# A change to a kernel

A Trainium2 kernel in raw Bass. Each change is traced through the code before it is run; then its result is given, and at the end why.

## The inputs

From the reference program:

~~~python
kernel_name = 'mk_cond_resid_d4_seqx_r8_5b4a4c'
~~~

The reference program's inputs, by name, type and shape:

~~~text
x: float32 [8, 128, 512]
itok_B_0_15: int32 [8]
itok_B_0_7: int32 [8]
itok_B_0_4: int32 [8]
itok_B_2_6: int32 [8]
L0_cond_weight: float32 [16, 512, 512]
L1_cond_W: float32 [512, 512]
L1_cond_Wr: float32 [8, 512]
L1_cond_A: float32 [8, 16, 512]
L1_cond_B: float32 [8, 512, 16]
L2_cond_weight: float32 [512, 512]
L2_cond_bias: float32 [512]
L2_cond_lora_A: float32 [5, 512, 32]
L2_cond_lora_B: float32 [512, 32]
L3_cond_W_gate: float32 [1376, 512]
L3_cond_W_up: float32 [1376, 512]
L3_cond_W_down: float32 [512, 1376]
L3_cond_A_gate: float32 [1, 16, 16, 512]
L3_cond_B_gate: float32 [1, 16, 1376, 16]
L3_cond_A_up: float32 [1, 16, 16, 512]
L3_cond_B_up: float32 [1, 16, 1376, 16]
L3_cond_A_down: float32 [1, 16, 16, 1376]
L3_cond_B_down: float32 [1, 16, 512, 16]
~~~

## The kernel

This version passes the check below. Parts that the changes do not touch are left out, as marked.

~~~python
from contextlib import ExitStack
import concourse.bass as bass
from concourse import mybir
F32 = mybir.dt.float32
F32R = mybir.dt.float32r
I32 = mybir.dt.int32
U32 = mybir.dt.uint32
ALU = mybir.AluOpType
ACT = mybir.ActivationFunctionType
AX_X = mybir.AxisListType.X
P = 128
B, S, D = 8, 128, 512
C = D // P
T = B * S
H = 2
HB = B // H
HT = T // H
# ... lines 18 to 21 left out
RG = 2 * R
FC = 11
LANG_BIAS = 5.0
SCALING1 = 2.0
SCALING = 0.5
BANK = 512
KC = C - 1
# ... lines 29 to 34 stand in the diff
    with ctx:
        base = (nc.sbuf_base + 31) // 32 * 32
        def at(name, off, shape, dt=F32):
            return nc.alloc_sbuf_tensor_at(name, [P, *shape], dt, offset=base + off)
        KB = 1024
        o_xf, o_xb, o_act = 0, 16 * KB, 48 * KB
        o_xa = o_act
# ... lines 42 to 44 left out
        o_wgu = 136 * KB
        o_raw = o_wgu + 16 * KB
        o_slot2 = o_raw + 16 * KB
        o_bst = o_slot2 + 8 * KB
        o_tp = o_bst + 8 * KB
        o_ad = o_tp + 8 * KB
        o_misc = o_ad + 11 * KB
        x_f = at("x_f", o_xf, [B, C, S])
        xa = at("xa", o_xa, [2, C, T], F32R)
        xb = at("xb", o_xb, [2, C, T], F32R)
# ... lines 55 to 69 left out
        a2_hl = at("a2_hl", o_ad, [B, C, 2, R2], F32R)
        b2_raw = at("b2_raw", o_bst + 5 * KB, [D])
        b2_st = at("b2_st", o_slot2, [D], F32R)
        uv = at("uv", o_w0 + 16 * KB, [T], F32R)
# ... lines 74 to 93 stand in the diff
            for k in shape:
                n *= k
            t = at(name, m[0], shape, dt)
# ... lines 97 to 107 stand in the diff
        lo_rows16 = own("lo_rows16", [1])
# ... lines 109 to 114 stand in the diff
        logits = own("logits", [HB, E])
        top_v = own("top_v", [HB, 8])
        top_i = own("top_i", [HB, 8], U32)
# ... lines 118 to 123 left out
        bank = [ctx.enter_context(nc.psum_tensor(f"bank{i}", [P, BANK], F32)) for i in range(8)]
        def sem(name):
            return ctx.enter_context(nc.semaphore(name))
        x_in = [sem(f"x_in{b}") for b in range(B)]
        w0c_in = [sem(f"w0c_in{c}") for c in range(C)]
        w0_in = [[sem(f"w0_in{i}_{k}") for k in range(KC)] for i in range(W0_RING)]
        aw1_in, b1_in, lang_in = sem("aw1_in"), sem("b1_in"), sem("lang_in")
# ... lines 131 to 137 stand in the diff
        out_sent = sem("out_sent")
        const_step, ident_ready, masks_ready, iota_ready = (sem(n) for n in (
            "const_step", "ident_ready", "masks_ready", "iota_ready"))
        t3_zeroed, td_zeroed = sem("t3_zeroed"), sem("td_zeroed")
        td_sel_step, td_banks_zeroed = sem("td_sel_step"), sem("td_banks_zeroed")
        x0_hi, x0_lo, aw1_split = sem("x0_hi"), sem("x0_lo"), sem("aw1_split")
        w0_raw_used, l0_tm, l0_tr = sem("w0_raw_used"), sem("l0_tm"), sem("l0_tr")
        l1_tm, l1_tr = sem("l1_tm"), sem("l1_tr")
# ... lines 146 to 151 stand in the diff
        w12_hi, gap_exp, hg_hi = sem("w12_hi"), sem("gap_exp"), sem("hg_hi")
        x_hi, t2_hi, t3_copied, t3_hi = sem("x_hi"), sem("t2_hi"), sem("t3_copied"), sem("t3_hi")
# ... lines 154 to 160 stand in the diff
            "w12_lo", "router_step", "gap_ready", "h_gated_ready"))
        hg_lo, x_sum, x_lo = sem("hg_lo"), sem("x_sum"), sem("x_lo")
# ... lines 163 to 169 stand in the diff
            return 8 * (l - 1) + C * h + o
        def thin1_bank(h, j):
            return bank[4 + j if h == 0 else j]
# ... lines 173 to 193 left out
        def t3_block(h, g, par):
            rows = slice(64 * par, 64 * par + 64)
# ... lines 196 to 204 stand in the diff
            src = bank[2 + h][rows, 0:2 * S].rearrange("p (q s) -> p q s", s=S)
            return dst[:, :, par], src
        DOWN_PIECES = [(o, slice(h * HT, (h + 1) * HT)) for h in range(H) for o in range(C)][:-1]
        DOWN_PIECES += [(C - 1, slice(first, first + 2 * S)) for first in (T - 4 * S, T - 2 * S)]
# ... lines 209 to 217 stand in the diff
            def ids_of(src, last):
                _, ids = nc.values_load_multi_w_load_instructions(
                    src[0:1, 0:B], engines=[mybir.EngineType.SP], min_val=0, max_val=last,
# ... lines 221 to 244 left out
            for o in range(C):
                sp.dma_start(w1_raw[:, o], w1[:, o]).then_inc(w1_in[o], 16)
            sp.dma_start(b1_raw[:], b1).then_inc(b1_in, 16)
            sp.wait_ge(w0_raw_used, 6)
            sp.wait_ge(w0_lo, KC * 6)
            sp.dma_start(w2_raw[:], w2).then_inc(w2_in, 16)
            for b in range(B):
# ... lines 252 to 286 stand in the diff
            for i, (o, cols) in enumerate(DOWN_PIECES):
                sp.wait_ge(x3_sum, i + 1)
                sp.dma_start(out[o, :, cols].rearrange("p (b s) -> p b s", s=S), x_f_tokens(o, cols)).then_inc(out_sent, 16)
            sp.wait_ge(out_sent, 16 * len(DOWN_PIECES))
        @block.gpsimd
        def _(pool):
# ... lines 293 to 298 left out
            for b in range(1, B):
# ... lines 300 to 303 left out
                pool.tensor_tensor(xa[:, 1, 1:C, cols], x_f[:, b, 1:C],
                                   xa[:, 0, 1:C, cols].bitcast(F32), ALU.subtract).then_inc(x0_lo, 1)
                if b == 2:
                    pool.wait_ge(aw1_in, 16)
                    pool.tensor_copy(aw1_hl[:, :, 0], aw1_raw[:]).then_inc(aw1_split, 1)
                    pool.wait_ge(aw1_split, 1)
                    pool.tensor_tensor(aw1_hl[:, :, 1], aw1_raw[:], aw1_hl[:, :, 0].bitcast(F32),
# ... lines 311 to 316 stand in the diff
            for g in range(2):
                for j in range(HB):
                    rows = slice(32 * j, 32 * j + 32)
                    first = 64 * (j % 2)
# ... lines 321 to 330 stand in the diff
                pool.tensor_copy(td_sel[rows, j // 2, first:first + 64],
                                 sel_raw[rows, 3 * P:3 * P + 64]).then_inc(td_sel_step, 1)
# ... lines 333 to 338 stand in the diff
            def high(dst, src):
                return act.activation(dst, src, ACT.Copy)
            def split_hi(name):
                s, n = split_source[name]
                act.wait_ge(s, n)
                raw, hi, _ = split_views(name)
                high(hi, raw).then_inc(w12_hi, 1)
# ... lines 346 to 398 left out
            def t2_uv_high(h):
                act.wait_ge(l2_tm, h + 1)
                high(uv[0:2 * R2, h * HT:(h + 1) * HT], bank[h][0:2 * R2]).then_inc(t2_uv_hi, 1)
# ... lines 402 to 414 stand in the diff
            t2_high(0)
# ... lines 416 to 424 stand in the diff
                act.wait_ge(l3_tm, h + 1)
                high(t3_sb[:, h], bank[h][:, 0:S]).then_inc(t3_copied, 1)
            def t3_high(h):
                act.wait_ge(t3_done, h + 1)
                act.wait_ge(t3_zeroed, 1)
# ... lines 430 to 447 stand in the diff
            def td_high(h):
                act.wait_ge(td_done, h + 1)
                act.wait_ge(td_zeroed, 1)
                for par in range(2):
# ... lines 452 to 485 stand in the diff
            def low(dst, src, hi):
                return dve.tensor_tensor(dst, src, hi.bitcast(F32), ALU.subtract)
            def split_lo(name):
                raw, hi, lo = split_views(name)
# ... lines 490 to 576 left out
            def x_add(l, h, o):
                n = number(l, h, o)
                dst = x_f_tokens(o, slice(h * HT, (h + 1) * HT))
                dve.wait_ge(main_done, n + 1)
                if l == 1:
                    ins = dve.tensor_tensor(dst, by_batch(bank[4 + n % 4][:]), dst, ALU.add)
                else:
                    ins = dve.scalar_tensor_tensor(out=dst, in0=by_batch(bank[4 + n % 4][:]), scalar=bias_sb[:, o:o + 1],
                                                   in1=dst, op0=ALU.add, op1=ALU.add)
                ins.then_inc(x_sum, 1)
            def x_low(l, h, o):
                cols = slice(h * HT, (h + 1) * HT)
                xs = xa if l == 1 else xb
                dve.wait_ge(x_hi, number(l, h, o) + 1)
                low(by_batch(xs[:, 1, o, cols]), x_f_tokens(o, cols), by_batch(xs[:, 0, o, cols])).then_inc(x_lo, 1)
# ... lines 592 to 599 left out
            def residual(l, h, between):
                for o in range(C + 1):
                    if o < C:
                        x_add(l, h, o)
                    if o > 0:
                        x_low(l, h, o - 1)
                        if between:
                            split_lo(between.pop(0))
# ... lines 608 to 614 left out
            def t2_uv_low(h):
                cols = slice(h * HT, (h + 1) * HT)
                dve.wait_ge(t2_uv_hi, h + 1)
                low(uv[2 * R2:4 * R2, cols], bank[h][0:2 * R2], uv[0:2 * R2, cols]).then_inc(t2_uv_lo, 1)
            def t2_low(h):
                cols = slice(h * HT, (h + 1) * HT)
                dve.wait_ge(masks_ready, 1)
                dve.wait_ge(t2_hi, h + 1)
# ... lines 623 to 645 stand in the diff
                for i, (g, par) in enumerate(T3_BLOCKS):
                    dst, src = t3_block(h, g, par)
                    dve.wait_ge(t3_hi, 4 * h + i + 1)
# ... lines 649 to 674 stand in the diff
                for par in range(2):
                    dst, src = td_block(h, par)
                    dve.scalar_tensor_tensor(out=dst, in0=dst.bitcast(F32), scalar=hi_lo[64 * par:64 * par + 64, 0:1],
                                             in1=src, op0=ALU.mult, op1=ALU.add).then_inc(td_lo, 1)
            def x3_add(i):
                o, cols = DOWN_PIECES[i]
                dst = x_f_tokens(o, cols)
# ... lines 682 to 711 stand in the diff
                act_low(PIECES - C + k)
            for k in range(C, len(DOWN_PIECES)):
                x3_add(k)
        @block.tensor
        def _(pe):
            def transposes(dst, srcs):
                for k, src in enumerate(srcs):
                    ins = pe.transpose(dst[:, k * P:(k + 1) * P], src, ident[:])
# ... lines 720 to 770 left out
            def split_product(dst, w_hi, w_lo, x, h, start, stop, cols=None):
                if cols is None:
                    cols = slice(h * HT, (h + 1) * HT)
                pe.matmul(dst, w_hi, x[0][:, cols], start=start, stop=False)
                pe.matmul(dst, w_hi, x[1][:, cols], start=False, stop=False)
                return pe.matmul(dst, w_lo, x[0][:, cols], start=False, stop=stop)
# ... lines 777 to 845 left out
            def sum_ranks(h):
                pe.wait_ge(t3_copied, h + 1)
                if h == 1:
                    pe.wait_ge(t3_lo, 4)
                for g in range(2):
                    for q in range(2):
# ... lines 852 to 905 stand in the diff
                                        act_f[:, fc, b * S:(b + 1) * S], start=(fc == 0), stop=(fc == FC - 1))
                    if fc == FC - 1:
                        ins.then_inc(td_tm, 1)
            def down_main(i, first, end):
                f, tokens = act_piece(i)
# ... lines 911 to 917 stand in the diff
                o, cols = DOWN_PIECES[i]
                for first in range(cols.start, cols.stop, 2 * S):
                    pair_cols = slice(first, first + 2 * S)
                    dst = down_bank(o, cols)[:, first - cols.start:first - cols.start + 2 * S]
                    ins = pe.matmul(dst, bd_st[:, first // (2 * S), o * P:(o + 1) * P],
                                    td_st[:, pair_cols], start=False, stop=(pair_cols.stop == cols.stop))
                ins.then_inc(down_done, 1)
            def spread_ranks(h):
                pe.wait_ge(td_copied, h + 1)
                for q in range(2):
                    ins = pe.matmul(bank[2 + h][:, q * S:(q + 1) * S], td_sel[:, q], td_sb[:, h], start=True,
                                    stop=True)
                ins.then_inc(td_done, 1)
            pe.wait_ge(ad_in, 16 * B)
# ... lines 932 to 941 stand in the diff
                first, end = (0, C) if h == 0 else (C, len(DOWN_PIECES))
                if f < FC - 1:
                    down_main(i, first, end).then_inc(act_used, 1)
                else:
                    for k in range(first, end):
                        ins = down_main(i, k, k + 1)
# ... lines 948 to 954 stand in the diff
                    pe.wait_ge(td_sel_step, 1 + HB)
                    for half in range(H):
# ... lines 957 to 1015 left out
~~~

## The check

Each version is built for the chip and then run in the instruction-level simulator with its race detector on. The run must end, and the outputs must be finite and agree with the reference within bounds. A version can fail by a data race, a semaphore race, a deadlock, NaN or inf, wrong values, a read of memory that it has not written, or a refusal by the build. The simulator fills memory that was never written with NaN and refuses most reads of bytes that still belong to an earlier tile.

## Change 1, to the kernel above

~~~diff
--- before.py
+++ after.py
@@ -29,6 +29,8 @@
 WARM_UP = 9
 W0_RING = 3
 ACT_RING = 8
+PAIRS = FC // 2
+A11, A12, A22, S1, S2, S3, S4 = range(7)
 def bass_four_residual_layers(nc, xT, ids0, ids1, ids2, ids3, w0, w1, aw1, b1, w2, a2, b2, bias2,
                               wgu, agu, sel, bgu, wd, ad, bd, out):
     ctx = ExitStack()
@@ -74,20 +76,28 @@
         t2_st = at("t2_st", o_w0 + 12 * KB, [T], F32R)
         agu_raw = at("agu_raw", o_w0 + 8 * KB, [B, C, RG])
         t3_sb = at("t3_sb", o_w0, [H, S])
-        t3_sel = at("t3_sel", o_ad + 8 * KB, [2, 2, P])
+        t3_sel = at("t3_sel", o_act + 68 * KB, [2, 2, P])
         t3_st = at("t3_st", o_tp, [2, T], F32R)
-        bgu_raw = [at(f"bgu_raw{i}", o_raw + i * 4 * KB, [B // 2, 2, P]) for i in range(2)]
-        wgu_raw = [at(f"wgu_raw{i}", o_raw + (8 + i * 4) * KB, [C, 2, P]) for i in range(2)]
+        bgu_raw = [at(f"bgu_raw{i}", o_slot2 + (4 - 4 * i) * KB, [B // 2, 2, P]) for i in range(2)]
         bgu_st = [at(f"bgu_st{i}", o_bst + i * 4 * KB, [B // 2, 2, P], F32R) for i in range(2)]
-        wgu_hl = [at(f"wgu_hl{i}", o_wgu + i * 8 * KB, [2, C, 2, P], F32R) for i in range(2)]
-        act_f = at("act_f", o_act, [FC, T])
-        act_hl = [at(f"act_hl{i}", o_xb + i * 4 * KB, [2, HT], F32R) for i in range(ACT_RING)]
+        wgu_hl = at("wgu_hl", o_wgu, [2, C, 2, P], F32R)
+        wgu_raw = [at(f"wgu_raw{i}", o_raw + i * 4 * KB, [C, 2, P]) for i in range(4)]
+        xt = [at(f"xt{i}", o_xa + i * 8 * KB, [2, 2, HT], F32R) for i in range(3)]
+        tx = [at(f"tx{i}", o_act + (52 + 4 * i) * KB, [HB, 2, S]) for i in range(4)]
+        s_tmp = at("s_tmp", o_ad + 6 * KB, [4, 2, P])
+        part = [[at(f"part{g}_{k}", o_act + (72 + 8 * g + 2 * k) * KB, [HT]) for k in range(4)] for g in range(2)]
+        act_f = at("act_f", o_act + 24 * KB, [FC, T])
         ad_raw = at("ad_raw", o_ad, [B, FC, R])
-        td_st = at("td_st", o_slot2 + 4 * KB, [T], F32R)
-        td_sb = at("td_sb", o_wgu, [H, S])
+        td_st = at("td_st", o_act + 68 * KB, [T], F32R)
+        td_sb = at("td_sb", o_wgu + 12 * KB, [H, S])
         td_sel = at("td_sel", o_ad + 10 * KB, [2, P])
-        bd_raw = at("bd_raw", o_raw, [B // 2, D])
+        bd_raw = at("bd_raw", o_tp, [B // 2, D])
         bd_st = at("bd_st", o_bst, [B // 2, D], F32R)
+        wd_raw = at("wd_raw", o_raw, [C, FC, P])
+        wd_hl = at("wd_hl", o_xb, [FC, 2, C, P], F32R)
+        act_hl = [at(f"act_hl{i}", off, [2, HT], F32R) for i, off in enumerate(
+            [o_act + 12 * KB, o_act + 16 * KB, o_act + 20 * KB, o_wgu, o_wgu + 4 * KB, o_wgu + 8 * KB,
+             o_act + 72 * KB, o_act + 76 * KB])]
         m = [o_misc]
         def own(name, shape, dt=F32):
             n = 4
@@ -97,11 +107,7 @@
             m[0] += (n + 31) // 32 * 32
             return t
         ident = own("ident", [P])
-        wd_raw = [own(f"wd_raw{i}", [FC, P]) for i in range(3)]
-        wd_raw += wd_raw[0:1]
-        w1_raw = at("w1_raw", m[0] - 11 * KB, [C, C, P])
-        wd_hl = [at(f"wd_hl{o}", o_act + (44 + 11 * o) * KB, [2, FC, P], F32R) for o in range(C)]
-        sel_raw = at("sel_raw", o_slot2 + 5 * KB, [4 * P + 1])
+        sel_raw = at("sel_raw", o_tp, [4 * P + 1])
         sel_r = own("sel_r", [3, P], F32R)
         hi_lo = own("hi_lo", [1])
         bias_sb = own("bias_sb", [C])
@@ -109,6 +115,8 @@
         lang_i = own("lang_i", [B], I32)
         lang_f = own("lang_f", [B])
         iota_e = own("iota_e", [E])
+        w1_raw = at("w1_raw", m[0], [C, C, P])
+        wc = [at("wc_up", o_wgu, [2, 7, 2, P], F32R), own("wc_gate", [2, 7, 2, P], F32R)]
         assert base + m[0] <= nc.sbuf_usable_end, (base + m[0], nc.sbuf_usable_end)
         m[0] = o_wgu + 15 * KB
         lang_bias = own("lang_bias", [B, E])
@@ -131,7 +139,7 @@
         w1_in = [sem(f"w1_in{o}") for o in range(C)]
         w2_in, a2_in, b2_in, bias_in = sem("w2_in"), sem("a2_in"), sem("b2_in"), sem("bias_in")
         agu_in, sel_in = sem("agu_in"), sem("sel_in")
-        wgu_in = [sem(f"wgu_in{i}") for i in range(2)]
+        wgu_in = [sem(f"wgu_in{i}") for i in range(4)]
         bgu_in = [sem(f"bgu_in{i}") for i in range(2)]
         ad_in, bd_in = sem("ad_in"), sem("bd_in")
         wd_in = [sem(f"wd_in{o}") for o in range(C)]
@@ -146,6 +154,13 @@
         l2_tm, l3_tm, t2_done, t3_done = sem("l2_tm"), sem("l3_tm"), sem("t2_done"), sem("t3_done")
         main_done = sem("main_done")
         gate_done, up_done = sem("gate_done"), sem("up_done")
+        p1_done, p5_done, p6_done, p7_done = sem("p1_done"), sem("p5_done"), sem("p6_done"), sem("p7_done")
+        c11_ready, c12_ready, c21_ready, c22_ready = (sem(n) for n in (
+            "c11_ready", "c12_ready", "c21_ready", "c22_ready"))
+        part_copied, c_added = sem("part_copied"), sem("c_added")
+        xt_formed, xt_hi, xt_lo = sem("xt_formed"), sem("xt_hi"), sem("xt_lo")
+        s_formed, wc_hi, wc_lo = sem("s_formed"), sem("wc_hi"), sem("wc_lo")
+        wd_hi, wd_lo = sem("wd_hi"), sem("wd_lo")
         td_tm, td_done, down_done = sem("td_tm"), sem("td_done"), sem("down_done")
         act_used = sem("act_used")
         w0_hi, y0_copied, x1_hi = sem("w0_hi"), sem("y0_copied"), sem("x1_hi")
@@ -154,7 +169,7 @@
         t3_sel_step = sem("t3_sel_step")
         sel_copied, t2_uv_hi, td_copied = sem("sel_copied"), sem("t2_uv_hi"), sem("td_copied")
         wgu_hi, bgu_hi, silu_done, act_hi = sem("wgu_hi"), sem("bgu_hi"), sem("silu_done"), sem("act_hi")
-        down_hi, td_hi = sem("down_hi"), sem("td_hi")
+        bd_hi, td_hi = sem("bd_hi"), sem("td_hi")
         w0_lo, x1_sum, x1_lo = sem("w0_lo"), sem("x1_sum"), sem("x1_lo")
         ranks_summed = sem("ranks_summed")
         w12_lo, router_step, gap_ready, h_gated_ready = (sem(n) for n in (
@@ -163,7 +178,7 @@
         t2_lo, t3_lo = sem("t2_lo"), sem("t3_lo")
         t2_uv_lo, hi_lo_copied = sem("t2_uv_lo"), sem("hi_lo_copied")
         wgu_lo, bgu_ready, act_mul, act_lo = sem("wgu_lo"), sem("bgu_ready"), sem("act_mul"), sem("act_lo")
-        down_lo, td_lo, x3_sum = sem("down_lo"), sem("td_lo"), sem("x3_sum")
+        bd_ready, td_lo, x3_sum = sem("bd_ready"), sem("td_lo"), sem("x3_sum")
         def w0_landed(b):
             return 16 * (b // W0_RING + (b % W0_RING > 0))
         def number(l, h, o):
@@ -196,9 +211,6 @@
             dst = t3_st[rows, g, h * HT:(h + 1) * HT].rearrange("p (q b s) -> p q b s", b=2, s=S)
             src = bank[2 + g][rows, 0:2 * S].rearrange("p (q s) -> p q s", s=S)
             return dst[:, :, par], src
-        down_splits = {f"wd_{o}": (wd_in[o], 16, wd_raw[o], wd_hl[o]) for o in range(C)}
-        down_splits["bd"] = (bd_in, 16 * B, bd_raw, bd_st)
-        down_nth = {name: i + 1 for i, name in enumerate(down_splits)}
         def td_block(h, par):
             rows = slice(64 * par, 64 * par + 64)
             dst = td_st[rows, h * HT:(h + 1) * HT].rearrange("p (q b s) -> p q b s", b=2, s=S)
@@ -209,9 +221,33 @@
         def down_bank(o, cols):
             last = o == C - 1 and cols.start == T - 2 * S
             return bank[4 if last else (4 + o if cols.start < HT else o)][:, cols.start % HT:(cols.stop - 1) % HT + 1]
+        def chunks_of(n):
+            return 2 * (n // 2) + 1, 2 * (n // 2) + 2
+        def raw_slot(fc):
+            return 0 if fc == 0 else (fc - 1) % 4 ^ 2
+        def raw_uses(fc):
+            return [raw_slot(k) for k in range(fc + 1)].count(raw_slot(fc))
+        def bgu_count(n, i):
+            return 1 + 2 * n + i + 1
+        def c_place(k):
+            return k // 2, k % 2
+        def wc_views(n, part_of):
+            f1, f2 = chunks_of(n)
+            g, w = n % 2, wc[1 - n % 2]
+            if part_of == 0:
+                src, rows = wgu_raw[raw_slot(f1)][:, :, g].rearrange("p (k c) m -> p k c m", k=2), slice(A11, A12 + 1)
+            elif part_of == 1:
+                src, rows = s_tmp[:], slice(S1, S4 + 1)
+            else:
+                src, rows = wgu_raw[raw_slot(f2)][:, 2:C, g].unsqueeze(1), slice(A22, A22 + 1)
+            return src, w[:, 0, rows], w[:, 1, rows]
+        def xt_views(k):
+            hl = [xb[:, i, 0:2, HT:T] if k == 3 else xt[k][:, i] for i in range(2)]
+            return [v.rearrange("p c (b s) -> p b c s", s=S) for v in hl]
         def act_piece(i):
             return i % FC, slice(i // FC * HT, (i // FC + 1) * HT)
         PIECES = H * FC
+        C_PART = (0, 2, 3, 1)
         block = ctx.enter_context(nc.Block())
         @block.sync
         def _(sp):
@@ -252,35 +288,45 @@
                 sp.dma_start(a2_raw[:, b], a2[adapter2[b]]).then_inc(a2_in, 16)
             sp.dma_start(b2_raw[:], b2).then_inc(b2_in, 16)
             sp.dma_start(bias_sb[:], bias2).then_inc(bias_in, 16)
+            sp.wait_ge(l0_tm, 8)
+            sp.wait_ge(l0_tr, 8)
             sp.dma_start(sel_raw[:], sel).then_inc(sel_in, 16)
-            sp.wait_ge(l0_tm, 8)
             for b in range(B):
                 sp.dma_start(agu_raw[:, b], agu[adapter3[b]]).then_inc(agu_in, 16)
-            def load_gate_up(fc, slot):
-                sp.dma_start(wgu_raw[slot][:], wgu[fc]).then_inc(wgu_in[slot], 16)
+            def load_wgu(fc):
+                sp.dma_start(wgu_raw[raw_slot(fc)][:], wgu[fc]).then_inc(wgu_in[raw_slot(fc)], 16)
+            def load_bgu(fc):
                 for b in range(B):
                     rows = slice(64 * (b % 2), 64 * (b % 2) + 64)
-                    sp.dma_start(bgu_raw[slot][rows, b // 2], bgu[adapter3[b], fc]).then_inc(bgu_in[slot], 16)
+                    sp.dma_start(bgu_raw[fc % 2][rows, b // 2], bgu[adapter3[b], fc]).then_inc(bgu_in[fc % 2], 16)
             sp.wait_ge(w12_lo, nth["w2_3"])
-            load_gate_up(0, 0)
-            load_gate_up(1, 1)
+            load_wgu(0)
+            load_bgu(0)
+            load_wgu(1)
+            load_wgu(2)
             sp.wait_ge(l2_tm, 2)
             for b in range(B):
                 sp.dma_start(ad_raw[:, b], ad[adapter3[b]]).then_inc(ad_in, 16)
-            with sp.Fori(0, 4) as i:
-                for u in range(2):
-                    fc = 2 * i + 2 + u
-                    sp.wait_ge(wgu_lo, 2 * i + 1 + u)
-                    sp.wait_ge(bgu_ready, 2 * i + 1 + u)
-                    load_gate_up(fc, u)
-            sp.wait_ge(wgu_lo, FC - 2)
-            sp.wait_ge(bgu_ready, FC - 2)
-            load_gate_up(FC - 1, 0)
-            for o in range(3):
-                sp.dma_start(wd_raw[o][:], wd[o]).then_inc(wd_in[o], 16)
-            sp.wait_ge(down_lo, down_nth["wd_0"])
-            sp.dma_start(wd_raw[3][:], wd[3]).then_inc(wd_in[3], 16)
-            sp.wait_ge(bgu_ready, FC)
+            sp.wait_ge(wgu_lo, 1)
+            sp.wait_ge(bgu_ready, 1)
+            load_bgu(2)
+            sp.wait_ge(main_done, 16)
+            load_bgu(1)
+            load_wgu(3)
+            load_wgu(4)
+            for p in range(1, PAIRS):
+                sp.wait_ge(bgu_ready, bgu_count(2 * p - 1, 1))
+                load_bgu(2 * p + 1)
+                load_bgu(2 * p + 2)
+                if p + 1 < PAIRS:
+                    sp.wait_ge(wc_lo, 3 * 2 * p)
+                    load_wgu(2 * p + 3)
+                    load_wgu(2 * p + 4)
+            sp.wait_ge(bgu_ready, bgu_count(2 * PAIRS - 1, 1))
+            sp.wait_ge(wc_lo, 3 * 2 * PAIRS)
+            for o in range(C):
+                sp.dma_start(wd_raw[:, o], wd[o]).then_inc(wd_in[o], 16)
+            sp.wait_ge(c22_ready, 2 * PAIRS)
             for b in range(B):
                 rows = slice(64 * (b % 2), 64 * (b % 2) + 64)
                 sp.dma_start(bd_raw[rows, b // 2], bd[adapter3[b]]).then_inc(bd_in, 16)
@@ -311,6 +357,7 @@
                                        ALU.subtract).then_inc(aw1_split, 1)
             pool.wait_ge(l0_tr, B)
             pool.wait_ge(w12_lo, nth["a2"])
+            pool.wait_ge(main_done, 8)
             pool.memset(t3_sel[:], 0.0).then_inc(t3_sel_step, 1)
             pool.wait_ge(t3_sel_step, 1)
             pool.wait_ge(sel_in, 16)
@@ -321,10 +368,8 @@
                     pool.tensor_copy(t3_sel[rows, g, j // 2, first:first + 64],
                                      sel_raw[rows, g * P:g * P + 64]).then_inc(t3_sel_step, 1)
                 pool.wait_ge(t3_sel_step, 1 + HB * (g + 1))
-            pool.memset(t3_st[:].bitcast(F32), 0.0).then_inc(t3_zeroed, 1)
             pool.memset(td_sel[:], 0.0).then_inc(td_sel_step, 1)
             pool.wait_ge(td_sel_step, 1)
-            pool.wait_ge(sel_in, 16)
             for j in range(HB):
                 rows = slice(32 * j, 32 * j + 32)
                 first = 64 * (j % 2)
@@ -333,6 +378,8 @@
             pool.wait_ge(td_sel_step, 1 + HB)
             pool.wait_ge(sel_copied, 1)
             pool.wait_ge(hi_lo_copied, 1)
+            pool.memset(t3_st[:].bitcast(F32), 0.0).then_inc(t3_zeroed, 1)
+            pool.wait_ge(t3_done, H)
             pool.memset(td_st[:].bitcast(F32), 0.0).then_inc(td_zeroed, 1)
         @block.scalar
         def _(act):
@@ -402,13 +449,38 @@
             def t2_high(h):
                 act.wait_ge(t2_done, h + 1)
                 high(t2_st[:, h * HT:(h + 1) * HT], bank[2 + h][:]).then_inc(t2_hi, 1)
-            def gate_up_hi(fc, slot, uses, free):
-                act.wait_ge(wgu_in[slot], 16 * uses)
-                if free is not None:
-                    act.wait_ge(up_done, free)
-                high(wgu_hl[slot][:, 0], wgu_raw[slot][:]).then_inc(wgu_hi, 1)
-                act.wait_ge(bgu_in[slot], 16 * B * uses)
-                high(bgu_st[slot][:], bgu_raw[slot][:]).then_inc(bgu_hi, 1)
+            def odd_hi():
+                act.wait_ge(wgu_in[raw_slot(0)], 16)
+                high(wgu_hl[:, 0], wgu_raw[raw_slot(0)][:]).then_inc(wgu_hi, 1)
+                act.wait_ge(bgu_in[0], 16 * B)
+                high(bgu_st[0][:], bgu_raw[0][:]).then_inc(bgu_hi, 1)
+            def wc_high(n, part_of):
+                src, hi, _ = wc_views(n, part_of)
+                if part_of == 0:
+                    if n == 1:
+                        act.wait_ge(up_done, H)
+                    if n >= 2:
+                        act.wait_ge(c21_ready, n - 1)
+                    for fc in chunks_of(n):
+                        act.wait_ge(wgu_in[raw_slot(fc)], 16 * raw_uses(fc))
+                elif part_of == 1:
+                    act.wait_ge(s_formed, 4 * (n + 1))
+                high(hi, src).then_inc(wc_hi, 1)
+            def bgu_high(n, i):
+                fc = chunks_of(n)[i]
+                act.wait_ge(bgu_in[fc % 2], 16 * B * (fc // 2 + 1))
+                if n >= 2:
+                    act.wait_ge(c22_ready, n - 1)
+                else:
+                    act.wait_ge(up_done, H)
+                high(bgu_st[fc % 2][:, :, n % 2], bgu_raw[fc % 2][:, :, n % 2]).then_inc(bgu_hi, 1)
+            def xt_high(k):
+                act.wait_ge(xt_formed, k + 1)
+                if k == 3:
+                    act.wait_ge(up_done, H)
+                else:
+                    act.wait_ge(main_done, 16)
+                high(xt_views(k)[0], tx[k][:]).then_inc(xt_hi, 1)
             t2_uv_high(0)
             act.wait_ge(sel_in, 16)
             high(sel_r[:], sel_raw[:, 0:3 * P].rearrange("p (g m) -> p g m", g=3)).then_inc(sel_copied, 1)
@@ -416,9 +488,10 @@
             for o in range(C):
                 x_high(2, 0, o)
             t2_uv_high(1)
-            gate_up_hi(0, 0, 1, None)
+            odd_hi()
             t2_high(1)
-            gate_up_hi(1, 1, 1, None)
+            for part_of in range(3):
+                wc_high(0, part_of)
             for o in range(C):
                 x_high(2, 1, o)
             def t3_copy(h):
@@ -430,18 +503,32 @@
                 for g, par in T3_BLOCKS:
                     dst, src = t3_block(h, g, par)
                     high(dst, src).then_inc(t3_hi, 1)
-            def silu(fc, h):
-                act.wait_ge(gate_done, 2 * fc + h + 1)
-                act.activation(act_f[:, fc, h * HT:(h + 1) * HT], bank[4 + 2 * h][:], ACT.Silu).then_inc(silu_done, 1)
+            def odd_silu(h):
+                act.wait_ge(gate_done, h + 1)
+                act.activation(act_f[:, 0, h * HT:(h + 1) * HT], bank[4 + 2 * h][:], ACT.Silu).then_inc(silu_done, 1)
+            def copy_part(n, k):
+                done, b = ((p1_done, 0), (p5_done, 2), (p6_done, 0), (p7_done, 0))[k]
+                act.wait_ge(done, n + 1)
+                if n == 0:
+                    act.wait_ge(xt_lo, 2)
+                if n >= 2:
+                    act.wait_ge(silu_done if n % 2 == 0 else act_mul, H + 4 * (n // 2))
+                high(part[n % 2][k][:], bank[4 * (n % 2) + b][:]).then_inc(part_copied, 1)
+            def silu(p, k):
+                i, h = c_place(k)
+                fc = chunks_of(2 * p)[i]
+                act.wait_ge(c_added, 8 * p + k + 1)
+                act.activation(act_f[:, fc, h * HT:(h + 1) * HT], part[0][C_PART[k]][:], ACT.Silu).then_inc(silu_done, 1)
             def act_high(i):
                 f, cols = act_piece(i)
                 if i >= ACT_RING:
                     act.wait_ge(act_used, i - ACT_RING + 1)
                 high(act_hl[i % ACT_RING][:, 0], act_f[:, f, cols]).then_inc(act_hi, 1)
-            def down_split_hi(name):
-                s, n, raw, hl = down_splits[name]
-                act.wait_ge(s, n)
-                high(hl[:] if name == "bd" else hl[:, 0], raw[:]).then_inc(down_hi, 1)
+            def wd_high(f):
+                if f == 0:
+                    for o in range(C):
+                        act.wait_ge(wd_in[o], 16)
+                high(wd_hl[:, f, 0], wd_raw[:, :, f]).then_inc(wd_hi, 1)
             def td_copy(h):
                 act.wait_ge(td_tm, h + 1)
                 high(td_sb[:, h], bank[h][:, 0:S]).then_inc(td_copied, 1)
@@ -452,34 +539,56 @@
                     dst, src = td_block(h, par)
                     high(dst, src).then_inc(td_hi, 1)
             t3_copy(0)
+            for k in range(2):
+                xt_high(k)
             t3_high(0)
             t3_copy(1)
-            silu(0, 0)
+            xt_high(2)
+            odd_silu(0)
             t3_high(1)
-            silu(0, 1)
-            with act.Fori(0, 4) as i:
-                for u in range(2):
-                    fc = 2 * i + 1 + u
-                    gate_up_hi(fc + 1, u, i + 2 if u == 0 else i + 2, 4 * i + 2 + 2 * u)
-                    for h in range(H):
-                        silu(fc, h)
-            gate_up_hi(FC - 1, 0, 6, 2 * (FC - 2))
-            for fc in (FC - 2, FC - 1):
-                for h in range(H):
-                    down_split_hi(f"wd_{2 * (fc - FC + 2) + h}")
-                    silu(fc, h)
-            act.wait_ge(up_done, 2 * FC)
-            act.wait_ge(act_mul, 2 * FC)
-            for i in range(6):
+            odd_silu(1)
+            for i in range(2):
+                bgu_high(0, i)
+            xt_high(3)
+            for n in range(2 * PAIRS):
+                p, g = divmod(n, 2)
+                more = n + 1 < 2 * PAIRS
+                if g == 1:
+                    for k in (2, 3):
+                        silu(p, k)
+                if more:
+                    wc_high(n + 1, 0)
+                copy_part(n, 0)
+                if more:
+                    wc_high(n + 1, 1)
+                copy_part(n, 1)
+                if more:
+                    wc_high(n + 1, 2)
+                copy_part(n, 2)
+                if more:
+                    for i in range(2):
+                        bgu_high(n + 1, i)
+                if g == 0:
+                    for k in (0, 1):
+                        silu(p, k)
+                copy_part(n, 3)
+            act.wait_ge(c22_ready, 2 * PAIRS)
+            for i in range(5):
+                wd_high(i)
+                if i == 0:
+                    act.wait_ge(act_mul, 2 * FC)
                 act_high(i)
-            down_split_hi("bd")
             for h in range(H):
                 td_copy(h)
-            for i in range(6, ACT_RING):
+            for i in range(5, FC):
+                wd_high(i)
                 act_high(i)
-            for h in range(H):
-                td_high(h)
-            for i in range(ACT_RING, PIECES):
+                if i == 7:
+                    for h in range(H):
+                        td_high(h)
+            act.wait_ge(bd_in, 16 * B)
+            high(bd_st[:], bd_raw[:]).then_inc(bd_hi, 1)
+            for i in range(FC, PIECES):
                 act_high(i)
         @block.vector
         def _(dve):
@@ -623,23 +732,89 @@
                 dve.scalar_tensor_tensor(out=t2_st[:, cols], in0=t2_st[:, cols].bitcast(F32),
                                          scalar=lo_rows16[:, 0:1], in1=bank[2 + h][:], op0=ALU.mult,
                                          op1=ALU.add).then_inc(t2_lo, 1)
-            def gate_up_lo(fc, slot, n):
-                dve.wait_ge(wgu_hi, n)
-                low(wgu_hl[slot][:, 1], wgu_raw[slot][:], wgu_hl[slot][:, 0]).then_inc(wgu_lo, 1)
-                dve.wait_ge(bgu_hi, n)
-                dve.scalar_tensor_tensor(out=bgu_st[slot][:], in0=bgu_st[slot][:].bitcast(F32),
-                                         scalar=lo_rows16[:, 0:1], in1=bgu_raw[slot][:],
-                                         op0=ALU.mult, op1=ALU.add).then_inc(bgu_ready, 1)
+            def low_rows(st, raw):
+                return dve.scalar_tensor_tensor(out=st, in0=st.bitcast(F32), scalar=lo_rows16[:, 0:1], in1=raw,
+                                                op0=ALU.mult, op1=ALU.add)
+            def odd_lo():
+                dve.wait_ge(wgu_hi, 1)
+                low(wgu_hl[:, 1], wgu_raw[raw_slot(0)][:], wgu_hl[:, 0]).then_inc(wgu_lo, 1)
+                dve.wait_ge(bgu_hi, 1)
+                low_rows(bgu_st[0][:], bgu_raw[0][:]).then_inc(bgu_ready, 1)
+            def form_s(n, k):
+                f1, f2 = chunks_of(n)
+                raw1, raw2 = wgu_raw[raw_slot(f1)], wgu_raw[raw_slot(f2)]
+                a = {"11": raw1[:, 0:2, n % 2], "12": raw1[:, 2:C, n % 2],
+                     "21": raw2[:, 0:2, n % 2], "22": raw2[:, 2:C, n % 2]}
+                if k == 0:
+                    for fc in (f1, f2):
+                        dve.wait_ge(wgu_in[raw_slot(fc)], 16 * raw_uses(fc))
+                    if n == 0:
+                        dve.wait_ge(l2_tm, H)
+                    else:
+                        dve.wait_ge(wc_lo, 3 * n - 1)
+                    ins = dve.tensor_tensor(s_tmp[:, 0], a["21"], a["22"], ALU.add)
+                elif k == 1:
+                    dve.wait_ge(s_formed, 4 * n + 1)
+                    ins = dve.tensor_tensor(s_tmp[:, 1], s_tmp[:, 0], a["11"], ALU.subtract)
+                elif k == 2:
+                    ins = dve.tensor_tensor(s_tmp[:, 2], a["11"], a["21"], ALU.subtract)
+                else:
+                    dve.wait_ge(s_formed, 4 * n + 3)
+                    ins = dve.tensor_tensor(s_tmp[:, 3], a["12"], s_tmp[:, 1], ALU.subtract)
+                ins.then_inc(s_formed, 1)
+            def wc_low(n, part_of):
+                src, hi, lo = wc_views(n, part_of)
+                dve.wait_ge(wc_hi, 3 * n + part_of + 1)
+                low(lo, src, hi).then_inc(wc_lo, 1)
+            def bgu_low(n, i):
+                fc = chunks_of(n)[i]
+                dve.wait_ge(bgu_hi, bgu_count(n, i))
+                low_rows(bgu_st[fc % 2][:, :, n % 2], bgu_raw[fc % 2][:, :, n % 2]).then_inc(bgu_ready, 1)
+            def form_t(k):
+                b11, b12, b21, b22 = (x_f[:, h * HB:(h + 1) * HB, 2 * d:2 * d + 2] for d in range(2) for h in range(H))
+                if k == 0:
+                    dve.wait_ge(x_sum, number(2, 1, 1) + 1)
+                    ins = dve.tensor_tensor(tx[0][:], b12, b11, ALU.subtract)
+                elif k == 1:
+                    dve.wait_ge(x_sum, number(2, 1, 3) + 1)
+                    dve.wait_ge(xt_formed, 1)
+                    ins = dve.tensor_tensor(tx[1][:], b22, tx[0][:], ALU.subtract)
+                elif k == 2:
+                    ins = dve.tensor_tensor(tx[2][:], b22, b12, ALU.subtract)
+                else:
+                    dve.wait_ge(xt_formed, 2)
+                    ins = dve.tensor_tensor(tx[3][:], b21, tx[1][:], ALU.subtract)
+                ins.then_inc(xt_formed, 1)
+            def xt_low(k):
+                hi, lo = xt_views(k)
+                dve.wait_ge(xt_hi, k + 1)
+                low(lo, tx[k][:], hi).then_inc(xt_lo, 1)
             t2_uv_low(0)
             dve.wait_ge(sel_in, 16)
             dve.tensor_copy(hi_lo[:], sel_raw[:, 4 * P:4 * P + 1]).then_inc(hi_lo_copied, 1)
             t2_low(0)
             residual(2, 0, [])
             t2_uv_low(1)
-            gate_up_lo(0, 0, 1)
+            odd_lo()
             t2_low(1)
-            gate_up_lo(1, 1, 2)
-            residual(2, 1, [])
+            for k in (0, 2, 1, 3):
+                form_s(0, k)
+            for part_of in range(3):
+                wc_low(0, part_of)
+            x_add(2, 1, 0)
+            x_add(2, 1, 1)
+            x_low(2, 1, 0)
+            form_t(0)
+            x_low(2, 1, 1)
+            x_add(2, 1, 2)
+            x_low(2, 1, 2)
+            x_add(2, 1, 3)
+            form_t(1)
+            x_low(2, 1, 3)
+            for k in range(2, 4):
+                form_t(k)
+            for k in range(2):
+                xt_low(k)
             def t3_low(h):
                 if h == 0:
                     dve.wait_ge(hi_lo_copied, 1)
@@ -649,26 +824,32 @@
                     dve.scalar_tensor_tensor(out=dst, in0=dst.bitcast(F32),
                                              scalar=hi_lo[64 * par:64 * par + 64, 0:1],
                                              in1=src, op0=ALU.mult, op1=ALU.add).then_inc(t3_lo, 1)
-            def act_product(fc, h):
-                n = 2 * fc + h
-                dve.wait_ge(silu_done, n + 1)
-                dve.wait_ge(up_done, n + 1)
-                dst = act_f[:, fc, h * HT:(h + 1) * HT]
+            def odd_product(h):
+                dve.wait_ge(silu_done, h + 1)
+                dve.wait_ge(up_done, h + 1)
+                dst = act_f[:, 0, h * HT:(h + 1) * HT]
                 dve.tensor_tensor(dst, bank[5 + 2 * h][:], dst, ALU.mult).then_inc(act_mul, 1)
+            def add_c(n, k):
+                ready, b = ((c11_ready, 1), (c12_ready, 2), (c21_ready, 3), (c22_ready, 0))[k]
+                dve.wait_ge(ready, n + 1)
+                dve.wait_ge(part_copied, 4 * n + C_PART[k] + 1)
+                dst = part[n % 2][C_PART[k]]
+                dve.tensor_tensor(dst[:], bank[4 * (n % 2) + b][:], dst[:], ALU.add).then_inc(c_added, 1)
+            def act_product(p, k):
+                i, h = c_place(k)
+                dst = act_f[:, chunks_of(2 * p)[i], h * HT:(h + 1) * HT]
+                dve.wait_ge(silu_done, H + 4 * p + k + 1)
+                dve.wait_ge(c_added, 8 * p + 4 + k + 1)
+                dve.tensor_tensor(dst, part[1][C_PART[k]][:], dst, ALU.mult).then_inc(act_mul, 1)
             def act_low(i):
                 f, cols = act_piece(i)
                 dve.wait_ge(act_hi, i + 1)
                 low(act_hl[i % ACT_RING][:, 1], act_f[:, f, cols], act_hl[i % ACT_RING][:, 0]).then_inc(act_lo, 1)
-            def down_split_lo(name):
-                _, _, raw, hl = down_splits[name]
-                dve.wait_ge(down_hi, down_nth[name])
-                if name == "bd":
-                    dve.scalar_tensor_tensor(out=hl[:], in0=hl[:].bitcast(F32), scalar=lo_rows16[:, 0:1],
-                                             in1=raw[:], op0=ALU.mult, op1=ALU.add).then_inc(down_lo, 1)
-                else:
-                    low(hl[:, 1], raw[:], hl[:, 0]).then_inc(down_lo, 1)
+            def wd_low(f):
+                dve.wait_ge(wd_hi, f + 1)
+                low(wd_hl[:, f, 1], wd_raw[:, :, f], wd_hl[:, f, 0]).then_inc(wd_lo, 1)
             def zero_td_bank(h):
-                dve.wait_ge(t3_copied, h + 1)
+                dve.wait_ge(c_added, 8 * PAIRS - 4)
                 dve.memset(bank[h][:, 0:S], 0.0).then_inc(td_banks_zeroed, 1)
             def td_low(h):
                 dve.wait_ge(td_hi, 2 * h + 2)
@@ -682,30 +863,58 @@
                 dve.wait_ge(down_done, i + 1)
                 dve.tensor_tensor(dst, by_batch(down_bank(o, cols)), dst, ALU.add).then_inc(x3_sum, 1)
             t3_low(0)
-            act_product(0, 0)
+            xt_low(2)
+            odd_product(0)
             t3_low(1)
+            odd_product(1)
+            for i in range(2):
+                bgu_low(0, i)
+            xt_low(3)
+            for n in range(2 * PAIRS):
+                p, g = divmod(n, 2)
+                more = n + 1 < 2 * PAIRS
+                if more:
+                    form_s(n + 1, 0)
+                    form_s(n + 1, 2)
+                if n > 0:
+                    for k in (2, 3):
+                        add_c(n - 1, k)
+                if more:
+                    form_s(n + 1, 1)
+                    wc_low(n + 1, 0)
+                    form_s(n + 1, 3)
+                if n > 0 and g == 0:
+                    for k in (2, 3):
+                        act_product(p - 1, k)
+                add_c(n, 0)
+                if more:
+                    for part_of in (1, 2):
+                        wc_low(n + 1, part_of)
+                if g == 1:
+                    act_product(p, 0)
+                add_c(n, 1)
+                if more:
+                    for i in range(2):
+                        bgu_low(n + 1, i)
+                if g == 1:
+                    act_product(p, 1)
             for h in range(H):
                 zero_td_bank(h)
-            act_product(0, 1)
-            with dve.Fori(0, 4) as i:
-                for u in range(2):
-                    fc = 2 * i + 1 + u
-                    gate_up_lo(fc + 1, u, fc + 2)
+            for k in (2, 3):
+                add_c(2 * PAIRS - 1, k)
+                act_product(PAIRS - 1, k)
+            for i in range(5):
+                wd_low(i)
+                act_low(i)
+            for i in range(5, FC):
+                wd_low(i)
+                act_low(i)
+                if i == 8:
                     for h in range(H):
-                        act_product(fc, h)
-            gate_up_lo(FC - 1, 0, FC)
-            for fc in (FC - 2, FC - 1):
-                for h in range(H):
-                    down_split_lo(f"wd_{2 * (fc - FC + 2) + h}")
-                    act_product(fc, h)
-            for i in range(6):
-                act_low(i)
-            down_split_lo("bd")
-            for i in range(6, ACT_RING):
-                act_low(i)
-            for h in range(H):
-                td_low(h)
-            for i in range(ACT_RING, PIECES - C):
+                        td_low(h)
+            dve.wait_ge(bd_hi, 1)
+            low_rows(bd_st[:], bd_raw[:]).then_inc(bd_ready, 1)
+            for i in range(FC, PIECES - C):
                 act_low(i)
             for k in range(C):
                 x3_add(k)
@@ -852,54 +1061,94 @@
                         ins = pe.matmul(bank[2 + g][:, q * S:(q + 1) * S], t3_sel[:, g, q], t3_sb[:, h], start=True,
                                         stop=True)
                 ins.then_inc(t3_done, 1)
-            def gate_up_main(g, h, slot):
+            def odd_main(g, h):
                 for c in range(C):
-                    hl = wgu_hl[slot]
-                    split_product(bank[4 + 2 * h + g][:], hl[:, 0, c, g], hl[:, 1, c, g],
+                    split_product(bank[4 + 2 * h + g][:], wgu_hl[:, 0, c, g], wgu_hl[:, 1, c, g],
                                   (xb[:, 0, c], xb[:, 1, c]), h, c == 0, False)
-            def gate_up_lora(g, h, slot):
+            def lora3(dst, fc, g, h, shared=True):
                 for q in range(2):
                     pair = 2 * h + q
-                    ins = pe.matmul(bank[4 + 2 * h + g][:, q * 2 * S:(q + 1) * 2 * S], bgu_st[slot][:, pair, g],
-                                    t3_st[:, g, pair * 2 * S:(pair + 1) * 2 * S], start=False, stop=(q == 1))
-                ins.then_inc(up_done if g else gate_done, 1)
+                    ins = pe.matmul(dst[:, q * 2 * S:(q + 1) * 2 * S], bgu_st[fc % 2][:, pair, g],
+                                    t3_st[:, g, pair * 2 * S:(pair + 1) * 2 * S], start=False, stop=(q == 1),
+                                    skip_group_check=shared)
+                return ins
+            def odd_lora(g, h):
+                lora3(bank[4 + 2 * h + g], 0, g, h, shared=False).then_inc(up_done if g else gate_done, 1)
+            def x_block(d, h):
+                cols = slice(h * HT, (h + 1) * HT)
+                return [[xb[:, i, 2 * d + c, cols] for c in range(2)] for i in range(2)]
+            def t_block(k):
+                return [[xt[k][:, i, c] for c in range(2)] for i in range(2)]
+            def product(dst, n, a, x, start, stop):
+                w = wc[1 - n % 2]
+                for c in range(2):
+                    hi, lo = w[:, 0, a, c], w[:, 1, a, c]
+                    pe.matmul(dst[:], hi, x[0][c], start=(start and c == 0), stop=False, skip_group_check=True)
+                    pe.matmul(dst[:], hi, x[1][c], start=False, stop=False, skip_group_check=True)
+                    ins = pe.matmul(dst[:], lo, x[0][c], start=False, stop=(stop and c == 1), skip_group_check=True)
+                return ins
+            def step3(n):
+                p, g = divmod(n, 2)
+                f1, f2 = chunks_of(n)
+                x, w, y, z = (bank[4 * g + k] for k in range(4))
+                pe.wait_ge(wc_lo, 3 * n + 1)
+                if n >= 2:
+                    pe.wait_ge(c_added, 4 * (n - 1))
+                product(x, n, A11, x_block(0, 0), True, True).then_inc(p1_done, 1)
+                product(w, n, A12, x_block(1, 0), True, False)
+                pe.wait_ge(bgu_ready, bgu_count(n, 0))
+                lora3(w, f1, g, 0).then_inc(c11_ready, 1)
+                pe.wait_ge(wc_lo, 3 * n + 2)
+                if n == 0:
+                    pe.wait_ge(xt_lo, 1)
+                product(y, n, S1, t_block(0), True, True).then_inc(p5_done, 1)
+                pe.wait_ge(part_copied, 4 * n + 1)
+                if n == 0:
+                    pe.wait_ge(xt_lo, 2)
+                product(x, n, S2, t_block(1), False, True).then_inc(p6_done, 1)
+                pe.wait_ge(part_copied, 4 * n + 2)
+                product(y, n, S4, x_block(1, 1), False, False)
+                lora3(y, f1, g, 1).then_inc(c12_ready, 1)
+                pe.wait_ge(part_copied, 4 * n + 3)
+                if n == 0:
+                    pe.wait_ge(xt_lo, 3)
+                product(x, n, S3, t_block(2), False, True).then_inc(p7_done, 1)
+                pe.wait_ge(wc_lo, 3 * n + 3)
+                if n == 0:
+                    pe.wait_ge(xt_lo, 4)
+                product(z, n, A22, x_block(0, 1), True, False)
+                pe.wait_ge(bgu_ready, bgu_count(n, 1))
+                lora3(z, f2, g, 0).then_inc(c21_ready, 1)
+                pe.wait_ge(part_copied, 4 * n + 4)
+                lora3(x, f2, g, 1).then_inc(c22_ready, 1)
             pe.wait_ge(agu_in, 16 * B)
             thin3(0)
             pe.wait_ge(t3_sel_step, 1 + 2 * HB)
             pe.wait_ge(x_lo, number(2, 0, C - 1) + 1)
             pe.wait_ge(wgu_lo, 1)
             pe.wait_ge(x_sum, number(2, 0, 0) + 1 + 5)
-            gate_up_main(0, 0, 0)
+            odd_main(0, 0)
             sum_ranks(0)
-            gate_up_main(1, 0, 0)
+            odd_main(1, 0)
             thin3(1)
             pe.wait_ge(bgu_ready, 1)
             pe.wait_ge(t3_lo, 4)
             for g in range(2):
-                gate_up_lora(g, 0, 0)
+                odd_lora(g, 0)
             pe.wait_ge(x_lo, number(2, 1, C - 1) + 1)
-            gate_up_main(0, 1, 0)
+            odd_main(0, 1)
             sum_ranks(1)
-            gate_up_main(1, 1, 0)
+            odd_main(1, 1)
             pe.wait_ge(t3_lo, 8)
             for g in range(2):
-                gate_up_lora(g, 1, 0)
-            with pe.Fori(0, (FC - 1) // 2) as i:
-                for u in range(2):
-                    fc = 2 * i + 1 + u
-                    slot = 1 - u
-                    pe.wait_ge(wgu_lo, fc + 1)
-                    pe.wait_ge(bgu_ready, fc + 1)
-                    for h in range(H):
-                        pe.wait_ge(silu_done, 2 * fc - 1 + h)
-                        gate_up_main(0, h, slot)
-                        gate_up_lora(0, h, slot)
-                        pe.wait_ge(act_mul, 2 * fc - 1 + h)
-                        gate_up_main(1, h, slot)
-                        gate_up_lora(1, h, slot)
+                odd_lora(g, 1)
+            for n in range(2 * PAIRS):
+                if n == 1:
+                    pe.wait_ge(act_mul, H)
+                step3(n)
             def down_ranks(fc):
                 for h in range(H):
-                    pe.wait_ge(act_mul, 2 * fc + h + 1)
+                    pe.wait_ge(act_mul, 2 * fc + h + 1 if fc >= FC - 2 else 2 * (FC - 2))
                     for j in range(HB):
                         b = HB * h + j
                         ins = pe.matmul(bank[h][32 * j:32 * j + R, 0:S], ad_raw[:, b, fc],
@@ -911,7 +1160,7 @@
                 hl = act_hl[i % ACT_RING]
                 for o, cols in DOWN_PIECES[first:end]:
                     here = slice(cols.start - tokens.start, cols.stop - tokens.start)
-                    ins = split_product(down_bank(o, cols), wd_hl[o][:, 0, f], wd_hl[o][:, 1, f],
+                    ins = split_product(down_bank(o, cols), wd_hl[:, f, 0, o], wd_hl[:, f, 1, o],
                                         (hl[:, 0], hl[:, 1]), None, f == 0, False, here)
                 return ins
             def down_lora(i):
@@ -932,10 +1181,11 @@
             pe.wait_ge(td_banks_zeroed, H)
             for fc in range(FC):
                 down_ranks(fc)
-            pe.wait_ge(down_lo, down_nth["wd_3"])
             for i in range(PIECES):
                 h, f = divmod(i, FC)
                 pe.wait_ge(act_lo, i + 1)
+                if h == 0:
+                    pe.wait_ge(wd_lo, f + 1)
                 if i == FC:
                     pe.wait_ge(td_lo, 4)
                     pe.wait_ge(x3_sum, 1)
@@ -948,7 +1198,7 @@
                         if k == end - 1:
                             ins.then_inc(act_used, 1)
                         if k == 0:
-                            pe.wait_ge(down_lo, down_nth["bd"])
+                            pe.wait_ge(bd_ready, 1)
                             pe.wait_ge(td_lo, 2)
                         down_lora(k)
                 if i == 2:
~~~

### Trace

1. Hunks in order.
 - Constants: PAIRS=5, and A11..S4 = 0..6.
 - Layout: t3_sel, td_st, td_sb, bd_raw, sel_raw, w1_raw, act_f, wd_raw, wd_hl and act_hl move. New: xt, tx, s_tmp, part, and wc (two sets). wgu_raw becomes four slots.
 - Semaphores: product, C, part, xt, wc and wd families are added.
 - Helpers: raw_slot, wc_views, xt_views, C_PART.
 - SP: sel goes after l0_tm/l0_tr, and the weight loads are unrolled.
 - Pool: main_done 8 is added, the t3_st memset moves later, and the td_st memset waits t3_done.
 - ACT, DVE, PE: ten seven-product steps replace the Fori loops, and the down phase splits wd per f.

2. Space. Own rows held three 5632 B wd_raw (16896 B). They now hold wc_gate, 2*7*2*128*4 = 14336 B. The total shrinks. w1_raw (8 KiB) starts at wc_gate's offset and fits inside it.

3. Byte map in KiB:
 - x_f 0-16, xb 16-48, xt 48-72, act_f 72-116, tx 100-116.
 - t3_sel 116-118, td_st 116-120, part 120-136.
 - wc_up 136-150, wgu_raw 152-168, bgu_raw[1] 168-172, bgu_raw[0] 172-176, bgu_st 176-184, t3_st/sel_raw/bd_raw 184-192.
 - s_tmp is at o_ad+6..10 and ad_raw takes 5632 B with R=16. wd_hl 16-60 meets act_hl[0] at 60. wd_raw is 22 KiB, 152-174.

4. Does the algebra hold? form_s gives S1=A21+A22, S2=S1-A11, S3=A11-A21, S4=A12-S2. form_t gives T1=B12-B11, T2=B22-T1, T3=B22-B12 and B21-T2, the negated T4.
 - Bank x holds P1, then P1+P6, then +P7. w holds P2. y holds P5, then +S4·B22. z holds A22·(B21-T2).
 - C11=part0+w. C12=part2(P1+P6)+y. C21=part3(P1+P6+P7)+z. C22=part1(P5)+x.
 - C_PART=(0,2,3,1) and banks 1,2,3,0 in `add_c` agree. The loras go f1/h0, f1/h1, f2/h0, f2/h1, each into one sum only. `c_place` gives the same pairs.

5. Accumulation bits: P1 starts bank x and P6 uses start False. The Trainium skill's PSUM page says ScalarE reads leave the bits, so P6 adds. Only the first matmul of P1, P2, P5 and z starts, each over a full 512-column bank, so no other open group is cleared.

6. Bank conflicts. copy_part(n,0) reads x while PE writes w and y. P6 waits `part_copied, 4 * n + 1`. S4 into y waits 4n+2, P7 waits 4n+3, and the final lora waits 4n+4. Reuse at n+2 waits `c_added, 4 * (n - 1)`: for n=2 that is 4, every add of n=0. n=1 waits act_mul 2. n=0 takes banks 0-3 after t3_lo 8, and t3_copied 2 was seen in sum_ranks(1).

7. Raw slots: fc 0..10 map to 0,2,3,0,1,2,3,0,1,2,3.
 - fc3 lands in slot 0 after wgu_lo 1, uses=2, wait 32. fc5/6 are loaded at wc_lo 6, when n=0 and n=1 have been split. fc7/8 need 12, fc9/10 need 18.
 - form_s(1,*) precedes wc_low(1,1) through s_formed, so wc_lo 6 covers those reads.
 - bgu: fc3/4 wait bgu_ready bgu_count(1,1)=5; the last, fc9/10, wait count(7,1)=17. ACT waits 128*(fc//2+1). wd_raw overlays bgu_raw and waits 21 and wc_lo 30.

8. s_tmp reuse: form_s(n,0) waits wc_lo 3n-1, the part-1 low of n-1, which itself followed its high. The order of k is 0,2,1,3. k=1 waits 4n+1 (S1), and k=3 waits 4n+3, met by the third increment, S2. Same-engine dependencies are thus semaphored.

9. wc reuse: n=2 overwrites wc_gate after c21_ready 1, set by the lora following A22 of n=0, the last wc read. wc_up at n=1 waits up_done 2, freeing wgu_hl. wc_gate over w1_raw at n=0: wgu_in came from loads behind w12_lo nth["w2_3"]; the w1 splits' place in nth is in lines left out.

10. Part reuse: copy_part(2) waits silu_done 6, all of pair 0. copy_part(3) waits act_mul 6. Pair 0's k=2,3 products stand in DVE trip 2, ahead of the adds there, so the value is reachable. Last: n=8 waits silu_done 18, n=9 waits act_mul 18.

11. Could the queues block each other?
 - Trip n=0: ACT does wc_high(1,0), copy0, wc_high(1,1), copy1, wc_high(1,2), copy2, bgu_high, silu, copy3.
 - DVE forms S before wc_low(1,1), and add_c(0,1) needs copy2 and c12, both before ACT's silu(0,1). PE's c22 needs copy3, and DVE asks for c22 only in trip 1.
 - Trip 5: silu(2,2) waits c_added 19, from add_c(4,2) early in DVE trip 5. form_s(6,0) before it needs fc7/8, loaded after bgu_ready 9 and wc_lo 12, both long met.
 - Trip 9: `more` is false. DVE ends with c_added 38, zeroes the banks (needs 36), then adds 39 and 40. No cycle appears.

12. bgu_st halves: n>=2 waits c22_ready n-1, the last lora of n-2 on the same g. n=0,1 wait up_done 2.

13. xt: k<3 overlay xa after main_done 16. k=3 overwrites xb c0:2, HT:T, after up_done 2; later products use only x_block(0,0), (1,0), (1,1) and, on purpose, this one for z. tx (100-116) lies under act_f fc 7..10, written from pair 3. Does tx[0] at x_sum 14 hit w2's split? Its address is in lines left out.

14. Pool and o_tp. sel_raw under t3_st: the memset waits sel_copied and hi_lo_copied, and pool's own copies are waited by td_sel_step 1+HB. td_st over t3_sel waits t3_done 2. bd_raw over t3_st waits c22_ready 10. Whether a2_raw touches 184 is not printed.

15. Down phase: wd_hl over xb/xt waits c22_ready 10. act_hl waits act_mul 22, so part and wc_up are dead. PE at i=2 spreads ranks after td_copied, issued by ACT after i=4. act_high(8) waits act_used 1. td_low comes at i=8, after td_high at i=7. bd_hi follows act_high(10), which needs act_used 3. PE asks bd_ready only inside i=10. act_mul order f=9 then f=10 matches 19..22.

16. Shapes: wc_views part 0 is [P,2,2,P], part 1 [P,4,2,P], part 2 [P,1,2,P], equal to rows 0:2, 3:7, 2:3. tx [HB,2,S] matches the x_f slices and the rearranged xt views.

17. Forecast: nothing printed fails. The riskiest access is the overlay of bank x by P6 and P7 while its values are being copied, closed by `pe.wait_ge(part_copied, 4 * n + 1)` and its successors. The remainder is hidden addresses of tensors that tx, sel_raw and bgu_raw may overlay. A pass is expected.

Verdict before the run: it passes the check (chance of passing: 80 in 100).

### Result

The version passed the check. It also gave the right result on a Trainium2 chip.

## Why change 1 passed

A near version failed with a data race:

~~~text
RaceCondition: Single-core race (core 0)
READ(s_tmp_98) without proper synchronization with prior op WRITE(s_tmp_98) which is DVE instruction #176, but this READ is only synchronized with DVE instructions through #175.
Prior Instruction I-1966 : DVE TensorTensor wait:S[s_formed]>=5 out=[dt.float32@s_tmp_98_set+256:[[1024, 128], [1, 256]]] in=[dt.float32@s_tmp_98_set:[[1024, 128], [1, 256]], dt.float32@wgu_raw2_89_set+128:[[1024, 128], [256, 2], [1, 128]]] op=AluOpType.subtract  update:S[s_formed]++1
[cut]
~~~

From that version to this one:

~~~diff
--- before.py
+++ after.py
@@ -751,4 +751,6 @@
                     if n == 0:
                         dve.wait_ge(l2_tm, H)
+                    else:
+                        dve.wait_ge(wc_lo, 3 * n - 1)
                     ins = dve.tensor_tensor(s_tmp[:, 0], a["21"], a["22"], ALU.add)
                 elif k == 1:
@@ -758,5 +760,5 @@
                     ins = dve.tensor_tensor(s_tmp[:, 2], a["11"], a["21"], ALU.subtract)
                 else:
-                    dve.wait_ge(s_formed, 4 * n + 2)
+                    dve.wait_ge(s_formed, 4 * n + 3)
                     ins = dve.tensor_tensor(s_tmp[:, 3], a["12"], s_tmp[:, 1], ALU.subtract)
                 ins.then_inc(s_formed, 1)
@@ -796,5 +798,5 @@
             odd_lo()
             t2_low(1)
-            for k in range(4):
+            for k in (0, 2, 1, 3):
                 form_s(0, k)
             for part_of in range(3):
~~~

The easiest place to break is the chain through `s_tmp` in `form_s`. The loop calls `form_s(n + 1, 0)`, then k 2, 1 and 3, so the block for n is counted as follows: k=0 gives 4n+1, k=2 gives 4n+2, k=1 gives 4n+3. k=3 reads `s_tmp[:, 1]`, which k=1 writes, so `dve.wait_ge(s_formed, 4 * n + 3)` is exactly enough.

The near version waited for 4n+2. At n=1 that is 6, met by k=2, while k=1 brings 7. Its message names this write: DVE #176, `wait:S[s_formed]>=5`, out at `s_tmp_98_set+256`, the place of `s_tmp[:, 1]`. The read was ordered only through #175. The reader is cut; likely it is `form_s(1, 3)`, which reads that block and had the short wait.

The deciding rule comes from the message: a read must be synchronized with the write itself, even on one engine. The Trainium skill's VectorE page agrees that program order does not make a same-engine read after write safe, but adds that one intervening DVE op removed the stale read. `wc_low(n + 1, 0)` stands between the two here, so harm from the near version on a chip is doubtful; not run.

The trace in hindsight. The forecast was right. Step 8 decided it: it matched the order 0, 2, 1, 3 to 4n+3 and to S2 as third increment. Step 17 ranked the bank x reuse as riskiest; the near run points at `s_tmp` instead, which step 8 had closed.

Step 10 has one false phrase: pair 0's products stand "ahead of the adds there". In DVE trip 2, `add_c(1, 2)` and `add_c(1, 3)` come first; the products precede only `add_c(2, 0)` and `add_c(2, 1)`. The value 6 stays reachable.

Steps 9, 13 and 14 left doubts resting on lines left out: the w1 split order, the address of w2's split and that of `a2_raw`. The pass settles all three for the checker, and the chip result was right as well.

To carry over. When instructions that share one counting semaphore are reordered, recount which increment each wait now stands for, and check that a same-engine read waits for the count of the write it reads, not of the op that used to hold that place.
